# Pairwise products stored depth-major, with the sum over the embedding depth moved from VectorE reductions into accumulating PE transposes

A Trainium2 kernel in raw Bass, reviewed for correctness before it was run.

## The reference

~~~python
import numpy as np
import jax
import jax.numpy as jnp
def _softmax(x, axis=-1):
    return jax.nn.softmax(x, axis=axis)
def _gelu(x):
    return jax.nn.gelu(x, approximate=True)
def _silu(x):
    return jax.nn.silu(x)
def _sigmoid(x):
    return jax.nn.sigmoid(x)
def _layernorm(x, axis=-1, eps=1e-05):
    m = jnp.mean(x, axis=axis, keepdims=True)
    v = jnp.var(x, axis=axis, keepdims=True)
    return (x - m) / jnp.sqrt(v + eps)
def _scatter_add(tgt, idx, src, axis=0):
    return tgt.at[idx].add(src)
def _segment_sum(src, seg, n):
    return jax.ops.segment_sum(src, seg, n)
kernel_name = 'mk_dlrm_tower_d1_rec_r8_b3b5a1'
def setup_inputs(seed: int=0):
    np.random.seed(seed)
    _w = jnp.asarray
    def _rec_inputs():
        import jax
        import jax.numpy as jnp
        _tk = jax.random.key(seed)
        dense_ctx = jax.random.normal(jax.random.fold_in(_tk, 190), (2048, 16), jnp.float32)
        ids = jnp.stack([jax.random.randint(jax.random.fold_in(_tk, 200 + f), (2048,), 0, v, jnp.int32) for f, v in enumerate([1250, 1250, 1000, 1000, 125000, 1000, 12500, 12500, 12500, 12500, 1250, 12500, 12500, 125000, 125000, 125000, 1000, 125000, 125000, 125000, 125000, 125000, 12500, 125000, 12500, 12500, 1000, 1000, 1250, 12500, 1250, 125000])], axis=1)
        tbl_0 = 0.05 * jax.random.normal(jax.random.fold_in(_tk, 500 + 0), (1250, 16), jnp.float32)
        tbl_1 = 0.05 * jax.random.normal(jax.random.fold_in(_tk, 500 + 1), (1250, 16), jnp.float32)
        tbl_2 = 0.05 * jax.random.normal(jax.random.fold_in(_tk, 500 + 2), (1000, 16), jnp.float32)
        tbl_3 = 0.05 * jax.random.normal(jax.random.fold_in(_tk, 500 + 3), (1000, 16), jnp.float32)
        tbl_4 = 0.05 * jax.random.normal(jax.random.fold_in(_tk, 500 + 4), (125000, 16), jnp.float32)
        tbl_5 = 0.05 * jax.random.normal(jax.random.fold_in(_tk, 500 + 5), (1000, 16), jnp.float32)
        tbl_6 = 0.05 * jax.random.normal(jax.random.fold_in(_tk, 500 + 6), (12500, 16), jnp.float32)
        tbl_7 = 0.05 * jax.random.normal(jax.random.fold_in(_tk, 500 + 7), (12500, 16), jnp.float32)
        tbl_8 = 0.05 * jax.random.normal(jax.random.fold_in(_tk, 500 + 8), (12500, 16), jnp.float32)
        tbl_9 = 0.05 * jax.random.normal(jax.random.fold_in(_tk, 500 + 9), (12500, 16), jnp.float32)
        tbl_10 = 0.05 * jax.random.normal(jax.random.fold_in(_tk, 500 + 10), (1250, 16), jnp.float32)
        tbl_11 = 0.05 * jax.random.normal(jax.random.fold_in(_tk, 500 + 11), (12500, 16), jnp.float32)
        tbl_12 = 0.05 * jax.random.normal(jax.random.fold_in(_tk, 500 + 12), (12500, 16), jnp.float32)
        tbl_13 = 0.05 * jax.random.normal(jax.random.fold_in(_tk, 500 + 13), (125000, 16), jnp.float32)
        tbl_14 = 0.05 * jax.random.normal(jax.random.fold_in(_tk, 500 + 14), (125000, 16), jnp.float32)
        tbl_15 = 0.05 * jax.random.normal(jax.random.fold_in(_tk, 500 + 15), (125000, 16), jnp.float32)
        tbl_16 = 0.05 * jax.random.normal(jax.random.fold_in(_tk, 500 + 16), (1000, 16), jnp.float32)
        tbl_17 = 0.05 * jax.random.normal(jax.random.fold_in(_tk, 500 + 17), (125000, 16), jnp.float32)
        tbl_18 = 0.05 * jax.random.normal(jax.random.fold_in(_tk, 500 + 18), (125000, 16), jnp.float32)
        tbl_19 = 0.05 * jax.random.normal(jax.random.fold_in(_tk, 500 + 19), (125000, 16), jnp.float32)
        tbl_20 = 0.05 * jax.random.normal(jax.random.fold_in(_tk, 500 + 20), (125000, 16), jnp.float32)
        tbl_21 = 0.05 * jax.random.normal(jax.random.fold_in(_tk, 500 + 21), (125000, 16), jnp.float32)
        tbl_22 = 0.05 * jax.random.normal(jax.random.fold_in(_tk, 500 + 22), (12500, 16), jnp.float32)
        tbl_23 = 0.05 * jax.random.normal(jax.random.fold_in(_tk, 500 + 23), (125000, 16), jnp.float32)
        tbl_24 = 0.05 * jax.random.normal(jax.random.fold_in(_tk, 500 + 24), (12500, 16), jnp.float32)
        tbl_25 = 0.05 * jax.random.normal(jax.random.fold_in(_tk, 500 + 25), (12500, 16), jnp.float32)
        tbl_26 = 0.05 * jax.random.normal(jax.random.fold_in(_tk, 500 + 26), (1000, 16), jnp.float32)
        tbl_27 = 0.05 * jax.random.normal(jax.random.fold_in(_tk, 500 + 27), (1000, 16), jnp.float32)
        tbl_28 = 0.05 * jax.random.normal(jax.random.fold_in(_tk, 500 + 28), (1250, 16), jnp.float32)
        tbl_29 = 0.05 * jax.random.normal(jax.random.fold_in(_tk, 500 + 29), (12500, 16), jnp.float32)
        tbl_30 = 0.05 * jax.random.normal(jax.random.fold_in(_tk, 500 + 30), (1250, 16), jnp.float32)
        tbl_31 = 0.05 * jax.random.normal(jax.random.fold_in(_tk, 500 + 31), (125000, 16), jnp.float32)
        _rk = jax.random.fold_in(_tk, 7)
        W_top1 = 0.0441942 * jax.random.normal(jax.random.fold_in(_tk, 801), (512, 512), jnp.float32)
        W_top2 = 0.0441942 * jax.random.normal(jax.random.fold_in(_tk, 802), (512, 256), jnp.float32)
        W_top3 = 0.0625 * jax.random.normal(jax.random.fold_in(_tk, 803), (256, 1), jnp.float32)
        b_top1 = jnp.zeros((512,), jnp.float32)
        b_top2 = jnp.zeros((256,), jnp.float32)
        return (dense_ctx, ids, tbl_0, tbl_1, tbl_2, tbl_3, tbl_4, tbl_5, tbl_6, tbl_7, tbl_8, tbl_9, tbl_10, tbl_11, tbl_12, tbl_13, tbl_14, tbl_15, tbl_16, tbl_17, tbl_18, tbl_19, tbl_20, tbl_21, tbl_22, tbl_23, tbl_24, tbl_25, tbl_26, tbl_27, tbl_28, tbl_29, tbl_30, tbl_31, W_top1, b_top1, W_top2, b_top2, W_top3)
    dense_ctx, ids, tbl_0, tbl_1, tbl_2, tbl_3, tbl_4, tbl_5, tbl_6, tbl_7, tbl_8, tbl_9, tbl_10, tbl_11, tbl_12, tbl_13, tbl_14, tbl_15, tbl_16, tbl_17, tbl_18, tbl_19, tbl_20, tbl_21, tbl_22, tbl_23, tbl_24, tbl_25, tbl_26, tbl_27, tbl_28, tbl_29, tbl_30, tbl_31, W_top1, b_top1, W_top2, b_top2, W_top3 = _rec_inputs()
    def _L0_rec_setup():
        import jax, jax.numpy as jnp
        import numpy as np
        def _pair_indices(num_fields: int):
            row, col = ([], [])
            for i in range(num_fields - 1):
                for j in range(i + 1, num_fields):
                    row.append(i)
                    col.append(j)
            return (np.asarray(row, dtype=np.int32), np.asarray(col, dtype=np.int32))
        key = jax.random.key(seed)
        B, F, D = (2048, 32, 16)
        x = jax.random.normal(key, (B, F, D), dtype=jnp.float32)
        return {'x': x}
    _L0_rec_all = _L0_rec_setup()
    _L0_rec_in = {k: v for k, v in _L0_rec_all.items() if k in ()}
    del _L0_rec_all
    return {'dense_ctx': dense_ctx, 'ids': ids, 'tbl_0': tbl_0, 'tbl_1': tbl_1, 'tbl_2': tbl_2, 'tbl_3': tbl_3, 'tbl_4': tbl_4, 'tbl_5': tbl_5, 'tbl_6': tbl_6, 'tbl_7': tbl_7, 'tbl_8': tbl_8, 'tbl_9': tbl_9, 'tbl_10': tbl_10, 'tbl_11': tbl_11, 'tbl_12': tbl_12, 'tbl_13': tbl_13, 'tbl_14': tbl_14, 'tbl_15': tbl_15, 'tbl_16': tbl_16, 'tbl_17': tbl_17, 'tbl_18': tbl_18, 'tbl_19': tbl_19, 'tbl_20': tbl_20, 'tbl_21': tbl_21, 'tbl_22': tbl_22, 'tbl_23': tbl_23, 'tbl_24': tbl_24, 'tbl_25': tbl_25, 'tbl_26': tbl_26, 'tbl_27': tbl_27, 'tbl_28': tbl_28, 'tbl_29': tbl_29, 'tbl_30': tbl_30, 'tbl_31': tbl_31, 'W_top1': W_top1, 'b_top1': b_top1, 'W_top2': W_top2, 'b_top2': b_top2, 'W_top3': W_top3}
def reference(dense_ctx, ids, tbl_0, tbl_1, tbl_2, tbl_3, tbl_4, tbl_5, tbl_6, tbl_7, tbl_8, tbl_9, tbl_10, tbl_11, tbl_12, tbl_13, tbl_14, tbl_15, tbl_16, tbl_17, tbl_18, tbl_19, tbl_20, tbl_21, tbl_22, tbl_23, tbl_24, tbl_25, tbl_26, tbl_27, tbl_28, tbl_29, tbl_30, tbl_31, W_top1, b_top1, W_top2, b_top2, W_top3):
    import jax
    import jax.numpy as jnp
    def _L0_rec_ref(x):
        import jax, jax.numpy as jnp
        import numpy as np
        def _pair_indices(num_fields: int):
            row, col = ([], [])
            for i in range(num_fields - 1):
                for j in range(i + 1, num_fields):
                    row.append(i)
                    col.append(j)
            return (np.asarray(row, dtype=np.int32), np.asarray(col, dtype=np.int32))
        num_fields = x.shape[1]
        row, col = _pair_indices(num_fields)
        return jnp.sum(x[:, row, :] * x[:, col, :], axis=2)
    e = jnp.stack([tbl_0[ids[:, 0]], tbl_1[ids[:, 1]], tbl_2[ids[:, 2]], tbl_3[ids[:, 3]], tbl_4[ids[:, 4]], tbl_5[ids[:, 5]], tbl_6[ids[:, 6]], tbl_7[ids[:, 7]], tbl_8[ids[:, 8]], tbl_9[ids[:, 9]], tbl_10[ids[:, 10]], tbl_11[ids[:, 11]], tbl_12[ids[:, 12]], tbl_13[ids[:, 13]], tbl_14[ids[:, 14]], tbl_15[ids[:, 15]], tbl_16[ids[:, 16]], tbl_17[ids[:, 17]], tbl_18[ids[:, 18]], tbl_19[ids[:, 19]], tbl_20[ids[:, 20]], tbl_21[ids[:, 21]], tbl_22[ids[:, 22]], tbl_23[ids[:, 23]], tbl_24[ids[:, 24]], tbl_25[ids[:, 25]], tbl_26[ids[:, 26]], tbl_27[ids[:, 27]], tbl_28[ids[:, 28]], tbl_29[ids[:, 29]], tbl_30[ids[:, 30]], tbl_31[ids[:, 31]]], axis=1)
    z = _L0_rec_ref(e)
    z = z.reshape(z.shape[0], -1)
    h = jnp.concatenate([z, dense_ctx], axis=1)
    h = jnp.maximum(h @ W_top1 + b_top1, 0.0)
    h = jnp.maximum(h @ W_top2 + b_top2, 0.0)
    y = h @ W_top3
    return y
_drawn_inputs = setup_inputs
def setup_inputs(seed=0):
    import zlib
    import numpy as np
    out = dict(_drawn_inputs(seed))
    spreads = {'b_top1': (0.0, 0.1), 'b_top2': (0.0, 0.1)}
    factors = {'tbl_0': 5.231,
     'tbl_1': 4.955,
     'tbl_2': 4.657,
     'tbl_3': 4.567,
     'tbl_4': 3.919,
     'tbl_5': 5.076,
     'tbl_6': 4.515,
     'tbl_7': 3.934,
     'tbl_8': 4.548,
     'tbl_9': 4.375,
     'tbl_10': 4.583,
     'tbl_11': 4.352,
     'tbl_12': 4.219,
     'tbl_13': 4.098,
     'tbl_14': 4.627,
     'tbl_15': 4.488,
     'tbl_16': 4.164,
     'tbl_17': 4.649,
     'tbl_18': 4.185,
     'tbl_19': 4.37,
     'tbl_20': 4.261,
     'tbl_21': 4.431,
     'tbl_22': 4.8,
     'tbl_23': 4.751,
     'tbl_24': 4.582,
     'tbl_25': 4.172,
     'tbl_26': 4.625,
     'tbl_27': 4.447,
     'tbl_28': 4.845,
     'tbl_29': 4.582,
     'tbl_30': 4.493,
     'tbl_31': 4.807}
    for name, (base, spread) in spreads.items():
        noise = np.random.default_rng([zlib.crc32(name.encode()), seed]).standard_normal(out[name].shape)
        drawn = base * np.exp(spread * noise) if base else spread * noise
        out[name] = jnp.asarray(drawn.astype(out[name].dtype))
    for name, factor in factors.items():
        out[name] = (out[name] * factor).astype(out[name].dtype)
    return out
~~~

## The kernel before

This version passed the check below.

~~~python
from contextlib import ExitStack
import concourse.bass as bass
from concourse import mybir
P = 128
SLOTS = 4
F32 = mybir.dt.float32
I32 = mybir.dt.int32
ALU = mybir.AluOpType
ACT = mybir.ActivationFunctionType
AX_X = mybir.AxisListType.X
def pair_blocks(fields):
    blocks, at, half = [], 0, fields // 2
    while half:
        blocks.append((half, at))
        at += (fields // (2 * half)) * half * half
        half //= 2
    return blocks, at
def before(turn, signals=1):
    return signals * (turn + 1)
def after(turn, signals=1):
    return signals * (turn + 2)
def dlrm_tower(nc, dense, ids, tables, w1, b1, w2, b2, w3, identity, out):
    B, F = ids.shape
    D = tables[0].shape[1]
    N1, N2 = w1.shape[1], w2.shape[1]
    ND = dense.shape[1]
    GROUPS = B // (P * SLOTS)
    GS = P * SLOTS
    K1, K2, K3 = w1.shape[0] // P, N1 // P, N2 // P
    blocks, PAIRS = pair_blocks(F)
    WIDE = blocks[0][0] ** 2
    assert PAIRS + ND == w1.shape[0]
    with ExitStack() as ctx:
        def sb(name, shape, dt=F32):
            return ctx.enter_context(nc.sbuf_tensor(name, shape, dt))
        def psum(name, shape):
            return ctx.enter_context(nc.psum_tensor(name, shape, F32))
        def sem(name):
            return ctx.enter_context(nc.semaphore(name))
        def slot_sems(name, n=SLOTS):
            return [sem(f"{name}{i}") for i in range(n)]
        idx = sb("idx", [P, SLOTS, F], I32)
        emb = sb("emb", [P, SLOTS, F * D])
        prod = sb("prod", [P, PAIRS * D])
        z = sb("z", [P, SLOTS, PAIRS + ND])
        zT = sb("zT", [P, K1, GS])
        h1 = sb("h1", [P, K2, GS])
        h2 = sb("h2", [P, K3, GS])
        y = sb("y", [1, B])
        w1_sb = sb("w1_sb", [P, K1, N1])
        w2_sb = sb("w2_sb", [P, K2, N2])
        w3_sb = sb("w3_sb", [P, K3])
        b1_sb = sb("b1_sb", [P, K2])
        b2_sb = sb("b2_sb", [P, K3])
        ident = sb("ident", [P, P])
        zT_ps = [psum(f"zT_ps{i}", [P, K1, P]) for i in range(2)]
        mlp_ps = [psum(f"mlp_ps{i}", [P, GS]) for i in range(2)]
        y_ps = psum("y_ps", [1, GS])
        weights_loaded = sem("weights_loaded")
        idx_loaded = slot_sems("idx_loaded")
        dense_loaded = slot_sems("dense_loaded")
        gather_begun = sem("gather_begun")
        gathered = slot_sems("gathered")
        multiplied = sem("multiplied")
        emb_used = slot_sems("emb_used")
        wide_summed = sem("wide_summed")
        rest_summed = sem("rest_summed")
        z_transposed = slot_sems("z_transposed")
        zT_copied = slot_sems("zT_copied")
        h1_made = sem("h1_made")
        h1_relu = sem("h1_relu")
        h2_made = sem("h2_made")
        h2_relu = sem("h2_relu")
        y_made = sem("y_made")
        y_copied = sem("y_copied")
        y_stored = sem("y_stored")
        block = ctx.enter_context(nc.Block())
        @block.sync
        def _(sp):
            def load_idx(s, row):
                sp.dma_start(idx[:, s, :], ids[bass.ds(row, P), :]).then_inc(idx_loaded[s], 16)
            def load_dense(s, row):
                sp.dma_start(z[:, s, PAIRS:], dense[bass.ds(row, P), :]).then_inc(dense_loaded[s], 16)
            for s in range(SLOTS):
                load_idx(s, s * P)
                load_dense(s, s * P)
            with sp.Fori(1, GROUPS) as g:
                for s in range(SLOTS):
                    sp.wait_ge(gathered[s], 16 * F * g)
                    load_idx(s, (g * SLOTS + s) * P)
                    sp.wait_ge(z_transposed[s], before(g))
                    load_dense(s, (g * SLOTS + s) * P)
        @block.gpsimd
        def _(pool):
            with pool.Fori(0, GROUPS) as g:
                for s in range(SLOTS):
                    pool.wait_ge(emb_used[s], before(g))
                    pool.wait_ge(idx_loaded[s], 16 * (g + 1))
                    pool.sem_inc(gather_begun, 1)
                    for f in range(F):
                        nc.gpsimd.indirect_dma_start(
                            emb[:, s, f * D:(f + 1) * D], None, tables[f],
                            bass.IndirectOffsetOnAxis(ap=idx[:, s, f:f + 1], axis=0)).then_inc(gathered[s], 16)
        @block.vector
        def _(dve):
            def multiply(s, half, at):
                n = F // (2 * half)
                e = emb[:, s, :].rearrange("p (b u j d) -> p b u j d", b=n, u=2, j=half)
                o = prod[:, at * D:(at + n * half * half) * D].rearrange(
                    "p (b j i d) -> p b j i d", b=n, j=half, i=half)
                if n < half:
                    for b in range(n):
                        low = e[:, b, 0, :, :].unsqueeze(1).to_broadcast([P, half, half, D])
                        high = e[:, b, 1, :, :].unsqueeze(2).to_broadcast([P, half, half, D])
                        last = nc.vector.tensor_tensor(o[:, b, :, :, :], low, high, ALU.mult)
                else:
                    for j in range(half):
                        high = e[:, :, 1, j, :].unsqueeze(2).to_broadcast([P, n, half, D])
                        last = nc.vector.tensor_tensor(o[:, :, j, :, :], e[:, :, 0, :, :], high, ALU.mult)
                return last
            for signal in (*emb_used, wide_summed, rest_summed):
                dve.sem_inc(signal, 1)
            with dve.Fori(0, GROUPS) as g:
                for s in range(SLOTS):
                    tile = g * SLOTS + s
                    dve.wait_ge(wide_summed, before(tile))
                    dve.wait_ge(gathered[s], 16 * F * (g + 1))
                    multiply(s, *blocks[0]).then_inc(multiplied, 1)
                    dve.wait_ge(rest_summed, before(tile))
                    for half, at in blocks[1:]:
                        last = multiply(s, half, at)
                    last.then_inc(multiplied, 1)
                    dve.wait_ge(z_transposed[s], before(g))
                    dve.wait_ge(multiplied, 2 * tile + 1)
                    nc.vector.reduce_sum(
                        z[:, s, 0:WIDE], prod[:, 0:WIDE * D].rearrange("p (q d) -> p q d", d=D),
                        AX_X).then_inc(wide_summed, 1)
                    dve.wait_ge(multiplied, 2 * tile + 2)
                    dve.sem_inc(emb_used[s], 1)
                    nc.vector.reduce_sum(
                        z[:, s, WIDE:PAIRS], prod[:, WIDE * D:].rearrange("p (q d) -> p q d", d=D),
                        AX_X).then_inc(rest_summed, 1)
        @block.tensor
        def _(pe):
            pe.wait_ge(weights_loaded, 16 * 6)
            for signal, count in ((h1_made, K2), (h2_made, K3), (y_made, 1), *((t, 1) for t in z_transposed)):
                pe.sem_inc(signal, count)
            with pe.Fori(0, GROUPS) as g:
                for s in range(SLOTS):
                    pe.wait_ge(wide_summed, after(g * SLOTS + s))
                    pe.wait_ge(rest_summed, after(g * SLOTS + s))
                    pe.wait_ge(dense_loaded[s], 16 * (g + 1))
                    if s >= 2:
                        pe.wait_ge(zT_copied[s - 2], after(g))
                    else:
                        pe.wait_ge(zT_copied[s + 2], before(g))
                    for c in range(K1):
                        last = nc.tensor.transpose(zT_ps[s % 2][:, c, :], z[:, s, c * P:(c + 1) * P], ident[:, :])
                    last.then_inc(z_transposed[s], 1)
                for s in range(SLOTS):
                    pe.wait_ge(zT_copied[s], after(g))
                for m in range(K2):
                    if m >= 2:
                        pe.wait_ge(h1_relu, before(g, K2) + m - 1)
                    else:
                        pe.wait_ge(h2_relu, before(g, K3))
                    for c in range(K1):
                        last = nc.tensor.matmul(mlp_ps[m % 2][:, :], w1_sb[:, c, m * P:(m + 1) * P], zT[:, c, :],
                                                start=(c == 0), stop=(c == K1 - 1))
                    last.then_inc(h1_made, 1)
                for m in range(K3):
                    pe.wait_ge(h1_relu, after(g, K2))
                    for c in range(K2):
                        last = nc.tensor.matmul(mlp_ps[m % 2][:, :], w2_sb[:, c, m * P:(m + 1) * P], h1[:, c, :],
                                                start=(c == 0), stop=(c == K2 - 1))
                    last.then_inc(h2_made, 1)
                pe.wait_ge(h2_relu, after(g, K3))
                pe.wait_ge(y_copied, before(g))
                for c in range(K3):
                    last = nc.tensor.matmul(y_ps[0:1, :], w3_sb[:, c:c + 1], h2[:, c, :],
                                            start=(c == 0), stop=(c == K3 - 1))
                last.then_inc(y_made, 1)
        @block.scalar
        def _(act):
            act.dma_start(ident[:, :], identity).then_inc(weights_loaded, 16)
            act.dma_start(b1_sb[:, :], b1).then_inc(weights_loaded, 16)
            act.dma_start(b2_sb[:, :], b2).then_inc(weights_loaded, 16)
            act.dma_start(w3_sb[:, :], w3).then_inc(weights_loaded, 16)
            act.dma_start(w1_sb[:, :, :], w1.rearrange("(c p) n -> p c n", p=P)).then_inc(weights_loaded, 16)
            act.dma_start(w2_sb[:, :, :], w2.rearrange("(c p) n -> p c n", p=P)).then_inc(weights_loaded, 16)
            act.wait_ge(weights_loaded, 16 * 6)
            for signal, count in ((h1_relu, K2), (h2_relu, K3), (y_copied, 1), *((t, 1) for t in zT_copied)):
                act.sem_inc(signal, count)
            with act.Fori(0, GROUPS) as g:
                act.wait_ge(h1_made, before(g, K2))
                for s in range(SLOTS):
                    act.wait_ge(z_transposed[s], after(g))
                    nc.scalar.copy(zT[:, :, s * P:(s + 1) * P], zT_ps[s % 2][:, :, :]).then_inc(zT_copied[s], 1)
                act.wait_ge(h2_made, before(g, K3))
                for m in range(K2):
                    act.wait_ge(h1_made, before(g, K2) + m + 1)
                    nc.scalar.activation(h1[:, m, :], mlp_ps[m % 2][:, :], ACT.Relu,
                                         bias=b1_sb[:, m:m + 1]).then_inc(h1_relu, 1)
                act.wait_ge(y_made, before(g))
                for m in range(K3):
                    act.wait_ge(h2_made, before(g, K3) + m + 1)
                    nc.scalar.activation(h2[:, m, :], mlp_ps[m % 2][:, :], ACT.Relu,
                                         bias=b2_sb[:, m:m + 1]).then_inc(h2_relu, 1)
                act.wait_ge(y_made, after(g))
                nc.scalar.copy(y[:, bass.ds(g * GS, GS)], y_ps[0:1, :]).then_inc(y_copied, 1)
                act.wait_ge(y_copied, after(g))
                act.dma_start(out[bass.ds(g * GS, GS), :].rearrange("b o -> o b"),
                              y[:, bass.ds(g * GS, GS)]).then_inc(y_stored, 16)
            act.wait_ge(y_stored, 16 * GROUPS)
def kernel(**inputs):
    import numpy as np
    import concourse.bacc as bacc
    from concourse.bass_utils import run_bass_kernel_spmd
    nc = bacc.Bacc("TRN2", target_bir_lowering=False, num_devices=1)
    arrays = {}
    def dram(name, a):
        a = np.ascontiguousarray(a)
        arrays[name] = a
        return nc.dram_tensor(name, a.shape, mybir.dt.from_np(a.dtype), kind="ExternalInput").ap()
    B, F = inputs["ids"].shape
    blocks, pairs = pair_blocks(F)
    rows = []
    for half, _ in blocks:
        for lower in range(0, F, 2 * half):
            for j in range(lower + half, lower + 2 * half):
                for i in range(lower, lower + half):
                    rows.append(i * F - i * (i + 1) // 2 + j - i - 1)
    w1 = np.asarray(inputs["W_top1"])
    rows += range(pairs, w1.shape[0])
    def by_partition(v):
        return np.asarray(v).reshape(-1, P).T
    args = [dram("dense", inputs["dense_ctx"]), dram("ids", inputs["ids"]),
            [dram(f"table_{f}", inputs[f"tbl_{f}"]) for f in range(F)],
            dram("w1", w1[rows]), dram("b1", by_partition(inputs["b_top1"])),
            dram("w2", inputs["W_top2"]), dram("b2", by_partition(inputs["b_top2"])),
            dram("w3", by_partition(inputs["W_top3"])), dram("identity", np.eye(P, dtype=np.float32))]
    out = nc.dram_tensor("out", (B, 1), F32, kind="ExternalOutput").ap()
    dlrm_tower(nc, *args, out)
    return run_bass_kernel_spmd(nc, [arrays], core_ids=[0]).results[0]["out"]
~~~

## The change

The change takes the two `reduce_sum` passes off VectorE. Products are written depth-major into a double-buffered `prod` of shape `[P, 2, D, PAIRS + ND]`, and the dense columns are loaded straight into its depth-0 plane. TensorE then transposes the 16 depth planes of each 128-column chunk into the same PSUM columns with `start=(d == 0)`, so the transpose and the sum over depth happen together. The tensor `z` and its semaphores go away; `multiplied[s]` and `summed[s]` hand the buffers between VectorE, TensorE and the DMA queues.

~~~diff
--- before.py
+++ after.py
@@ -40,10 +40,9 @@
         def slot_sems(name, n=SLOTS):
             return [sem(f"{name}{i}") for i in range(n)]
         idx = sb("idx", [P, SLOTS, F], I32)
         emb = sb("emb", [P, SLOTS, F * D])
-        prod = sb("prod", [P, PAIRS * D])
-        z = sb("z", [P, SLOTS, PAIRS + ND])
+        prod = sb("prod", [P, 2, D, PAIRS + ND])
         zT = sb("zT", [P, K1, GS])
         h1 = sb("h1", [P, K2, GS])
         h2 = sb("h2", [P, K3, GS])
         y = sb("y", [1, B])
@@ -60,13 +59,10 @@
         idx_loaded = slot_sems("idx_loaded")
         dense_loaded = slot_sems("dense_loaded")
         gather_begun = sem("gather_begun")
         gathered = slot_sems("gathered")
-        multiplied = sem("multiplied")
-        emb_used = slot_sems("emb_used")
-        wide_summed = sem("wide_summed")
-        rest_summed = sem("rest_summed")
-        z_transposed = slot_sems("z_transposed")
+        multiplied = slot_sems("multiplied")
+        summed = slot_sems("summed")
         zT_copied = slot_sems("zT_copied")
         h1_made = sem("h1_made")
         h1_relu = sem("h1_relu")
         h2_made = sem("h2_made")
@@ -74,28 +70,34 @@
         y_made = sem("y_made")
         y_copied = sem("y_copied")
         y_stored = sem("y_stored")
         block = ctx.enter_context(nc.Block())
+        def prod_free(s, g):
+            return (summed[s - 2], after(g)) if s >= 2 else (summed[s + 2], before(g))
         @block.sync
         def _(sp):
             def load_idx(s, row):
                 sp.dma_start(idx[:, s, :], ids[bass.ds(row, P), :]).then_inc(idx_loaded[s], 16)
             def load_dense(s, row):
-                sp.dma_start(z[:, s, PAIRS:], dense[bass.ds(row, P), :]).then_inc(dense_loaded[s], 16)
+                sp.dma_start(prod[:, s % 2, 0, PAIRS:], dense[bass.ds(row, P), :]).then_inc(dense_loaded[s], 16)
             for s in range(SLOTS):
                 load_idx(s, s * P)
+            for s in range(2):
+                load_dense(s, s * P)
+            for s in range(2, SLOTS):
+                sp.wait_ge(summed[s - 2], after(0))
                 load_dense(s, s * P)
             with sp.Fori(1, GROUPS) as g:
                 for s in range(SLOTS):
                     sp.wait_ge(gathered[s], 16 * F * g)
                     load_idx(s, (g * SLOTS + s) * P)
-                    sp.wait_ge(z_transposed[s], before(g))
+                    sp.wait_ge(*prod_free(s, g))
                     load_dense(s, (g * SLOTS + s) * P)
         @block.gpsimd
         def _(pool):
             with pool.Fori(0, GROUPS) as g:
                 for s in range(SLOTS):
-                    pool.wait_ge(emb_used[s], before(g))
+                    pool.wait_ge(multiplied[s], before(g))
                     pool.wait_ge(idx_loaded[s], 16 * (g + 1))
                     pool.sem_inc(gather_begun, 1)
                     for f in range(F):
                         nc.gpsimd.indirect_dma_start(
@@ -105,10 +107,10 @@
         def _(dve):
             def multiply(s, half, at):
                 n = F // (2 * half)
                 e = emb[:, s, :].rearrange("p (b u j d) -> p b u j d", b=n, u=2, j=half)
-                o = prod[:, at * D:(at + n * half * half) * D].rearrange(
-                    "p (b j i d) -> p b j i d", b=n, j=half, i=half)
+                o = prod[:, s % 2, :, at:at + n * half * half].rearrange(
+                    "p d (b j i) -> p b j i d", b=n, j=half, i=half)
                 if n < half:
                     for b in range(n):
                         low = e[:, b, 0, :, :].unsqueeze(1).to_broadcast([P, half, half, D])
                         high = e[:, b, 1, :, :].unsqueeze(2).to_broadcast([P, half, half, D])
@@ -117,47 +119,37 @@
                     for j in range(half):
                         high = e[:, :, 1, j, :].unsqueeze(2).to_broadcast([P, n, half, D])
                         last = nc.vector.tensor_tensor(o[:, :, j, :, :], e[:, :, 0, :, :], high, ALU.mult)
                 return last
-            for signal in (*emb_used, wide_summed, rest_summed):
+            for signal in multiplied:
                 dve.sem_inc(signal, 1)
             with dve.Fori(0, GROUPS) as g:
                 for s in range(SLOTS):
-                    tile = g * SLOTS + s
-                    dve.wait_ge(wide_summed, before(tile))
+                    dve.wait_ge(*prod_free(s, g))
                     dve.wait_ge(gathered[s], 16 * F * (g + 1))
-                    multiply(s, *blocks[0]).then_inc(multiplied, 1)
-                    dve.wait_ge(rest_summed, before(tile))
-                    for half, at in blocks[1:]:
+                    for half, at in blocks:
                         last = multiply(s, half, at)
-                    last.then_inc(multiplied, 1)
-                    dve.wait_ge(z_transposed[s], before(g))
-                    dve.wait_ge(multiplied, 2 * tile + 1)
-                    nc.vector.reduce_sum(
-                        z[:, s, 0:WIDE], prod[:, 0:WIDE * D].rearrange("p (q d) -> p q d", d=D),
-                        AX_X).then_inc(wide_summed, 1)
-                    dve.wait_ge(multiplied, 2 * tile + 2)
-                    dve.sem_inc(emb_used[s], 1)
-                    nc.vector.reduce_sum(
-                        z[:, s, WIDE:PAIRS], prod[:, WIDE * D:].rearrange("p (q d) -> p q d", d=D),
-                        AX_X).then_inc(rest_summed, 1)
+                    last.then_inc(multiplied[s], 1)
         @block.tensor
         def _(pe):
             pe.wait_ge(weights_loaded, 16 * 6)
-            for signal, count in ((h1_made, K2), (h2_made, K3), (y_made, 1), *((t, 1) for t in z_transposed)):
+            for signal, count in ((h1_made, K2), (h2_made, K3), (y_made, 1), *((t, 1) for t in summed)):
                 pe.sem_inc(signal, count)
             with pe.Fori(0, GROUPS) as g:
                 for s in range(SLOTS):
-                    pe.wait_ge(wide_summed, after(g * SLOTS + s))
-                    pe.wait_ge(rest_summed, after(g * SLOTS + s))
+                    pe.wait_ge(multiplied[s], after(g))
                     pe.wait_ge(dense_loaded[s], 16 * (g + 1))
                     if s >= 2:
                         pe.wait_ge(zT_copied[s - 2], after(g))
                     else:
                         pe.wait_ge(zT_copied[s + 2], before(g))
                     for c in range(K1):
-                        last = nc.tensor.transpose(zT_ps[s % 2][:, c, :], z[:, s, c * P:(c + 1) * P], ident[:, :])
-                    last.then_inc(z_transposed[s], 1)
+                        for d in range(D):
+                            n = P if d == 0 else min(P, PAIRS - c * P)
+                            last = nc.tensor.matmul(
+                                zT_ps[s % 2][0:n, c, :], prod[:, s % 2, d, c * P:c * P + n], ident[:, :],
+                                start=(d == 0), stop=(d == D - 1), is_transpose=True)
+                    last.then_inc(summed[s], 1)
                 for s in range(SLOTS):
                     pe.wait_ge(zT_copied[s], after(g))
                 for m in range(K2):
                     if m >= 2:
@@ -193,9 +185,9 @@
                 act.sem_inc(signal, count)
             with act.Fori(0, GROUPS) as g:
                 act.wait_ge(h1_made, before(g, K2))
                 for s in range(SLOTS):
-                    act.wait_ge(z_transposed[s], after(g))
+                    act.wait_ge(summed[s], after(g))
                     nc.scalar.copy(zT[:, :, s * P:(s + 1) * P], zT_ps[s % 2][:, :, :]).then_inc(zT_copied[s], 1)
                 act.wait_ge(h2_made, before(g, K3))
                 for m in range(K2):
                     act.wait_ge(h1_made, before(g, K2) + m + 1)
~~~

## The check

The check is the build for the chip, then a run in the instruction-level simulator with its race detector on. The run must end, and the outputs must be finite and agree with the reference within bounds. The ways it can end:

A. it passes
B. a data race: two accesses to the same memory (SBUF, PSUM or DRAM) that nothing orders, a PSUM bank conflict among them
C. a semaphore race: a wait that different increments can meet, or an increment or clear that is not ordered with a wait and can change what the wait sees
D. deadlock or hang: instructions wait on each other for ever, whether the build finds the cycle, the simulator stops, or the run times out
E. NaN or inf turns up in an output or on the way
F. wrong values: finite, but they differ from the reference by more than the check allows
G. a read of memory that was never written or still holds another tile's data, or an access out of bounds
H. the build refuses the kernel: no space, an operand or instruction that the hardware rules do not allow, or a check of the builder such as low-precision accumulation
I. the chip stops the program with an error

## The review, before the run

Sizes: B=2048, F=32, D=16, so GROUPS=4, PAIRS=496, K1=4.

**Accumulating transposes (least trusted).** Each chunk runs 16 matmuls with `is_transpose=True, start=(d == 0), stop=(d == D - 1)`. The result is right only if a transpose without `start` adds. The Trainium skill's PSUM page says that transposes of 1- and 2-byte elements never accumulate, and that an fp32 transpose does set the written bits. All operands here are fp32, so adding is the expected behaviour. If the simulator overwrites instead, only plane 15 survives and the values are wrong. The builder might also refuse these flags on a transpose.

**One bank, four groups.** `zT_ps[i]` is 4·128·4 = 2048 bytes, exactly one bank. `start` for chunk c+1 clears the bits of the whole bank. The depth loop is inside the chunk loop, so chunk c is already complete and its data stays. Safe.

**The ragged chunk.** For c=3, `n` is 128 at d=0 and min(128, 496−384)=112 afterwards. Rows 112–127 receive only the dense columns, as wanted. Columns 496–511 of planes 1–15 are never written and never read. The closing matmul covers 112 rows while the opening one covered 128. Both touch the same four quadrants, but a group checker that works by single partitions could object.

**`prod` reuse.** Its writers are VectorE and the dense DMA; its reader is TensorE. Both writers wait on `prod_free(s, g)`. For s≥2 that is `summed[s-2]` ≥ g+2, the same trip's earlier user of the half. For s<2 it is `summed[s+2]` ≥ g+1, the previous trip's user, and at g=0 the initial increment meets it. The prologue waits `summed[s - 2], after(0)` for slots 2 and 3; slots 0 and 1 start on fresh memory. TensorE waits `multiplied[s]` ≥ g+2 and `dense_loaded[s]` ≥ 16(g+1). Safe.

**Dense DMA against VectorE writes.** These are unordered, but the bytes are disjoint: columns 496–511 of plane 0 against columns 0–495 of every plane. Only a detector using bounding ranges would report them, since the product writes are strided by 512 elements.

**`emb`.** The gather waits `multiplied[s]` ≥ g+1, incremented by the last product of the previous trip. That comes after every read of `emb[:, s]`, because VectorE works in order. The previous version relied on the same last-instruction signal.

**Semaphore races.** A second increment of `summed[s]` needs the next trip's products and dense load, and both come after the waits on the current value. A second `multiplied[s]` needs fresh gathers and a freed half. ACT's wait on `summed[s]` is closed because TensorE waits every `zT_copied[s]` before the next trip. No wait can be met by a wrong increment.

**Deadlock.** SP may hold idx2 of trip g behind `summed[3]` of trip g−1, and idx3 behind `summed[0]` of trip g. The latter needs only idx0 and dense0 of trip g, already issued. Idx0 of trip g+1 follows `summed[1]` of trip g, which needs idx1. No cycle.

**Shapes.** The wide output has (j, i, d) strides 16, 1, 512. The narrow form has (b, i, d) strides half², 1, 512. Each fits three free dimensions. `lhsT` is [128, n], `rhs` is [128, 128] and the output is [n, 128], the orientation of the old `transpose`. The pair order at `at + b·half² + j·half + i` is unchanged, so the reordered `w1` still matches.

**Space.** `prod` takes 64 KiB per partition and the total is about 113 KiB, which fits. PSUM still uses five banks.

**Numerics.** Sixteen fp32 terms are added in fp32. No reduced precision appears.

Every ordering question closes on a line of code. What remains is the treatment of accumulating fp32 transposes, and the documented behaviour favours the kernel.

A 0.68, B 0.06, C 0.02, D 0.02, E 0.01, F 0.10, G 0.02, H 0.07, I 0.02

Forecast: A

## The result

The version passed the check.

## Why

**The sum over depth.** TensorE now forms each pair's sum by sixteen fp32 transposes into the same PSUM columns, with `start=(d == 0), stop=(d == D - 1), is_transpose=True`. The Trainium skill's PSUM page bars accumulation for transposes of 1- and 2-byte elements and records that an fp32 transpose sets the written bits.

The pass settles the simulator's behaviour. Had each transpose overwritten, the pair rows would hold only plane 15. Table entries have a spread near 0.22, so the 496 pair sums carry a total variance near 20, against 16 for the dense columns. Losing most of that would be visible in the output.

**Four chunks in one bank.** `zT_ps[i]` fills one 2 KiB bank, and a start clears the bits of the whole bank. The loops run `for c in range(K1):` outside and `for d in range(D):` inside, so chunk c is complete before chunk c+1 starts. With the loops swapped and the same `start`, the starts of later chunks would clear the bits of chunks 0 to 2. Their plane 1 would then overwrite plane 0. That variant was not run.

**The ragged chunk.** The line `n = P if d == 0 else min(P, PAIRS - c * P)` gives 128 rows at plane 0 and 112 at planes 1 to 15 when c is 3. Rows 112 to 127 receive the dense columns once. Using `n = P` for every plane would read columns 496 to 511 of planes 1 to 15, which nothing writes. The simulator fills such memory with NaN (not run). Using 112 at plane 0 as well would drop the dense features and leave PSUM rows 112 to 127 of that chunk, which ACT copies, unwritten (not run).

**Reuse of `prod`.** Two halves serve four slots. `prod_free` returns `(summed[s - 2], after(g))` for slots 2 and 3, because the earlier user of the half belongs to the same trip. It returns `(summed[s + 2], before(g))` for slots 0 and 1.

With one initial increment, `summed[s]` reaches g+2 after trip g. Slot 2 in trip 0 therefore waits for 2, which is slot 0's transposes done. Slot 0 in trip 1 waits for 2, which is slot 2's transposes of trip 0. Writing `before(g)` for slots 2 and 3 would be met one trip early. The products would then run into TensorE's reads (not run).

**Two writers in one half.** The dense DMA waits on the same pair through `sp.wait_ge(*prod_free(s, g))`; in trip 0 the prologue takes that place. Nothing orders it against VectorE's products in the same half, and nothing need do so. It writes columns 496 to 511 of plane 0, and the products write columns 0 to 495. The pass shows that the detector does not flag these interleaved accesses.

**`emb`.** `last.then_inc(multiplied[s], 1)` sits on the last product of the slot, and the gather waits `multiplied[s], before(g)`. The version before raised `emb_used[s]` after waiting on the increment of its last product. VectorE no longer reads its own output, so the waits between products and reductions could go.

**Semaphores.** ACT waits `summed[s], after(g)`. TensorE cannot raise that count again before passing `pe.wait_ge(zT_copied[s], after(g))`, which follows ACT's copy. The waits of SP and VectorE on `summed` are closed by the dense load and the products that the next increment needs.

**Not settled.** No run with a part left out is shown, so the need for each wait rests on reading. The check's bounds are not printed, and no timing is shown, so any gain in speed is open.

## On a chip

The simulator pass leaves open whether silicon adds sixteen fp32 transposes into one PSUM region exactly as the simulator does. The Trainium skill's PSUM page reports that an fp32 transpose sets the written bits and denies accumulation only to 1- and 2-byte transposes, but it prints no measurement of an accumulating fp32 transpose. Nothing shown is a run of this kernel on a chip.

## The review in hindsight

The forecast was right. The deciding step was to separate transposes by element size: "All operands here are fp32, so adding is the expected behaviour." Transposes of 2-byte elements would have led to the opposite conclusion.

The second useful step was to check the loop nest against the bank-wide clear: "The depth loop is inside the chunk loop, so chunk c is already complete and its data stays." The `prod_free` counts were worked out for both pairs of slots and for the prologue.

Besides the simulator's treatment of accumulating transposes, three doubts were left open: a builder that refuses these flags on a transpose, a group checker over the 128-row opening and 112-row closing, and a detector working on bounding ranges. The pass answers all of them for this tool.

One statement is slightly loose. "If the simulator overwrites instead, only plane 15 survives" does not hold for rows 112 to 127 of the last chunk, which are written only at plane 0 and would keep the dense values. The predicted symptom, wrong values, is unaffected.

## What to carry to other kernels

When a reduction moves into PSUM accumulation through transposes, check the element size first: 1- and 2-byte transposes overwrite, whatever their flags say. Accumulating fp32 transposes passed here in the simulator; a run on a chip is still owed. Then check that every group in a bank finishes before the next `start` there, since a start clears the written bits of the whole bank in the quadrants it writes.

Where a chunk is ragged, list which rows and planes are ever written, and match the extent of each matmul to that list. Check also that the `start` matmul covers every row that a later matmul of the group adds to: on trn2 it sets the written bits for whole 32-partition quadrants, so a later, wider matmul would add onto stale data. When slots outnumber buffer halves, work out for each slot whether the previous user of its half belongs to the same trip or to the one before.
